# A change to a kernel

A Trainium2 kernel in raw Bass. Each change is traced through the code before it is run; then its result is given, and at the end why.

## The inputs

From the reference program:

~~~python
kernel_name = 'mk_conv_seq_d1_conv_nhwc256_f00ea6'
~~~

The reference program's inputs, by name, type and shape:

~~~text
x: float32 [16, 64, 64, 256]
L0_conv_qkv_w: float32 [256, 768]
L0_conv_qkv_b: float32 [768]
L0_conv_proj_w: float32 [256, 256]
L0_conv_proj_b: float32 [256]
L0_conv_n1_w: float32 [256]
L0_conv_n1_b: float32 [256]
L0_conv_n2_w: float32 [256]
L0_conv_n2_b: float32 [256]
L0_conv_mlp_w1: float32 [256, 512]
L0_conv_mlp_b1: float32 [512]
L0_conv_mlp_w2: float32 [512, 256]
L0_conv_mlp_b2: float32 [256]
~~~

## The kernel

This version passes the check below. Parts that the changes do not touch are left out, as marked.

~~~python
from contextlib import ExitStack
import numpy as np
import concourse.bass as bass
from concourse import mybir
ALU = mybir.AluOpType
ACT = mybir.ActivationFunctionType
F32 = mybir.dt.float32
F16 = mybir.dt.float16
BF16 = mybir.dt.bfloat16
U32 = mybir.dt.uint32
AX = mybir.AxisListType
P = 128
IMAGES, SIDE, C = 16, 64, 256
HEADS = 8
HD = C // HEADS
HID = 2 * C
G = C // P
PAIRS = HEADS // 2
TS = 8
WIN = TS + 2
NK = WIN * WIN
NQ = TS * TS
TILES = SIDE // TS
BPI = SIDE // TS
BANDS = IMAGES * BPI
TOK = TS * SIDE
XROWS = WIN
XTOK = XROWS * SIDE
PITCH = SIDE + 2
PADTOK = XROWS * PITCH
HALF = TILES // 2 * NK
VW = 2 * HD + 1
MT = HID // P
WS = 16.0
INV = 1.0 / WS
M0 = 32
MASKED_Q, MASKED_K = -32768.0, 32768.0
KPAD = P - NK
SIGN, MAGNITUDE = 0x80000000, 0x7FFFFFFF
N_LOADS = 16 + 2 * PAIRS
# ... lines 41 to 48 stand in the diff
    ident = np.eye(P, dtype=np.float32)
    ident_ws = np.eye(P, dtype=np.float32) * np.float32(WS)
    marks = np.zeros((P, WIN, WIN), np.float32)
    for r in range(WIN):
        marks[r, r, :] = MASKED_K
        marks[WIN + r, :, r] = MASKED_K
    marks = marks.reshape(P, 1, NK)
    key_scores = np.repeat(marks, PAIRS, axis=1)
    key_probs = np.concatenate([key_scores, np.zeros((P, PAIRS, KPAD), np.float32)], axis=2)
    for p in range(PAIRS):
        key_probs[[M0 + p, M0 + PAIRS + p], p, :NK] = -1.0
    query = np.zeros((BPI, 2 * WIN, TILES, 2, TS, TS), np.float32)
# ... lines 61 to 80 left out
def build(nc, x, qkv_w, qkv_b, proj_w, proj_b, n1_w, n1_b, n2_w, n2_b, mlp_w1, mlp_b1, mlp_w2, mlp_b2,
# ... lines 82 to 84 left out
    with ExitStack() as ctx:
        def sb(name, shape, dt):
            return ctx.enter_context(nc.sbuf_tensor(name, shape, dt))
        def sem(name):
            return ctx.enter_context(nc.semaphore(name))
        ps = ctx.enter_context(nc.psum_tensor("ps", [P, 8, 512], F32))
        ident = sb("ident", [P, P], F32)
        ident_ws = sb("ident_ws", [P, P], F32)
# ... lines 93 to 95 left out
        ones16 = sb("ones16", [P, TOK], F16)
# ... lines 97 to 101 left out
        wproj_hi, wproj_lo = sb("wproj_hi", [P, 2, C], F16), sb("wproj_lo", [P, 2, C], F16)
        w1_hi, w1_lo = sb("w1_hi", [P, G, HID], F16), sb("w1_lo", [P, G, HID], F16)
        w2_hi, w2_lo = sb("w2_hi", [P, MT, C], F16), sb("w2_lo", [P, MT, C], F16)
# ... lines 105 to 107 left out
        b1_in, b1 = sb("b1_in", [P, MT], F32), sb("b1", [P, MT], F32)
        bqk_in, bqk = sb("bqk_in", [P, 2 * G], F32), sb("bqk", [P, 2 * G], F32)
        bias = sb("bias", [P, 2 * C], F16)
        xin = [sb(f"xin{i}", [P, XTOK // P, C], F32) for i in range(2)]
        xT = [sb(f"xT{i}", [P, G, XROWS, PITCH], F32) for i in range(2)]
        a_hi = [sb(f"a_hi{i}", [P, G, TILES * NK + KPAD], F16) for i in range(2)]
        a_lo = [sb(f"a_lo{i}", [P, G, TILES * NK + KPAD], F16) for i in range(2)]
        k_hi = [sb(f"k_hi{i}", [P, G, TILES * NK + KPAD], F16) for i in range(2)]
        k_lo = [sb(f"k_lo{i}", [P, G, TILES * NK + KPAD], F16) for i in range(2)]
        q_hi = [sb(f"q_hi{i}", [P, G, TILES, 4, NQ], F16) for i in range(2)]
        q_lo = [sb(f"q_lo{i}", [P, G, TILES, 4, NQ], F16) for i in range(2)]
        qmask = [sb(f"qmask{i}", [P, TILES, P], BF16) for i in range(2)]
        o_hi = [sb(f"o_hi{i}", [P, 2, TOK], F16) for i in range(2)]
        o_lo = [sb(f"o_lo{i}", [P, 2, TOK], F16) for i in range(2)]
        v_hi = [sb(f"v_hi{i}", [P, PAIRS, VW], F16) for i in range(2)]
        v_lo = [sb(f"v_lo{i}", [P, PAIRS, VW], F16) for i in range(2)]
# ... lines 124 to 129 left out
        o_norm = [sb(f"o_norm{i}", [P, PAIRS, HD], F32) for i in range(2)]
        ln1_s, ln1_u = sb("ln1_s", [P, G * PADTOK], F32), sb("ln1_u", [P, G * PADTOK], F32)
        ln2_s, ln2_u = sb("ln2_s", [P, G * TOK], F32), sb("ln2_u", [P, G * TOK], F32)
        h = [sb(f"h{i}", [P, G, TOK], F32) for i in range(2)]
        b_hi, b_lo = sb("b_hi", [P, G, TOK], F16), sb("b_lo", [P, G, TOK], F16)
        g32 = sb("g32", [P, MT, TOK], F32)
        g_hi, g_lo = sb("g_hi", [P, MT, TOK], F16), sb("g_lo", [P, MT, TOK], F16)
# ... lines 137 to 147 left out
        pe_x, pe_q, pe_k, pe_proj, pe_m1, pe_m2 = (sem("pe_" + s) for s in ("x", "q", "k", "proj", "m1", "m2"))
        pe_s, pe_v, pe_max, pe_st, pe_av, pe_ot = (sem("pe_" + s) for s in ("s", "v", "max", "st", "av", "ot"))
        xT_ready, h_ready, abs1, abs2, sum1, sum2 = (sem("dve_" + s) for s in ("xT", "h", "abs1", "abs2", "sum1", "sum2"))
        asinh1, asinh2, a_hi_ready, b_hi_ready = (sem("dve_" + s) for s in ("asinh1", "asinh2", "a_hi", "b_hi"))
        q_lo_ready, k_lo_ready, g_hi_ready = (sem("dve_" + s) for s in ("q_lo", "k_lo", "g_hi"))
        max32_ready, max_hi_ready, max_ready = (sem("dve_" + s) for s in ("max32", "max_hi", "max"))
        v_lo_ready, maxrow_ready = sem("dve_v_lo"), sem("dve_maxrow")
        recip_ready, norm_ready, o_lo_ready = (sem("dve_" + s) for s in ("recip", "norm", "o_lo"))
        sq1, ln1a, root1, log1, sq2, ln2a, root2, log2 = (
            sem("act_" + s) for s in ("sq1", "ln1a", "root1", "log1", "sq2", "ln2a", "root2", "log2"))
        q_hi_ready, k_hi_ready, gelu_ready, y_ready = (sem("act_" + s) for s in ("q_hi", "k_hi", "gelu", "y"))
        v_hi_ready, prob_ready, p_hi_ready, o_hi_ready = (sem("act_" + s) for s in ("v_hi", "prob", "p_hi", "o_hi"))
        a_lo_ready, b_lo_ready, g_lo_ready, p_lo_ready = (sem("pool_" + s) for s in ("a_lo", "b_lo", "g_lo", "p_lo"))
        block = ctx.enter_context(nc.Block())
        def flat(t):
            return t[:].rearrange("p g r c -> p (g r c)")
        def flat2(t):
            return t[:].rearrange("p g n -> p (g n)")
# ... lines 166 to 172 stand in the diff
            return max(t * per + n, 0) if isinstance(t, int) else t * per + n
        def run(eng, step):
            step(-1, 1, False, True, False, False)
            step(0, 0, True, True, False, False)
            step(1, 1, True, True, True, False)
            with eng.Fori(0, (BANDS - 4) // 2) as i:
                step(i * 2 + 2, 0, True, True, True, True)
                step(i * 2 + 3, 1, True, True, True, True)
            step(BANDS - 2, 0, True, True, True, True)
            step(BANDS - 1, 1, True, False, True, True)
            step(BANDS, 0, False, False, True, True)
            step(BANDS + 1, 1, False, False, False, True)
        def window(t, g, c):
            return t[:, g, NK * c:NK * c + P]
        def keys(t, g, half):
            return t[:, g, half * HALF:(half + 1) * HALF]
        def by_window(t, g):
            return t[:, g, 0:TILES * NK].rearrange("p (c r j) -> p c r j", r=WIN, j=WIN)
        def in_windows(u, g):
            a = u[:, g * PADTOK:(g + 1) * PADTOK]
            return bass.AP(a.tensor, a.offset, [list(a.ap[0]), [TS, TILES], [PITCH, WIN], [1, WIN]])
        @block.sync
        def _(sp):
# ... lines 196 to 220 left out
            def load_edge_x(t, par):
# ... lines 222 to 226 left out
                for slot in (beyond, beside):
                    at = slot * SIDE
                    sp.dma_start(xin[par][at % P:at % P + SIDE, at // P, :], x_rows[edge:edge + SIDE]).then_inc(edge_in, 16)
# ... lines 230 to 235 left out
            def store_y(t, par):
                for n in range(2):
                    sp.wait_ge(y_ready, signals(t, 2, n + 1))
# ... lines 239 to 256 left out
            sp.wait_ge(pe_x, signals(BANDS - 2, 4, 0))
            load_edge_x(BANDS - 1, 1)
            sp.wait_ge(pe_st, signals(BANDS - 2, TILES, 0))
# ... lines 260 to 262 left out
            for n in range(2):
                sp.wait_ge(y_out[n], 16 * BANDS)
# ... lines 265 to 269 left out
        def _(pe):
            D = [ps[:, n, :] for n in range(3)]
            def mm(o, a, b, start=False, stop=False):
                return pe.matmul(o, a, b, start=start, stop=stop, skip_group_check=True)
            def three(o, a_parts, b_parts, start, stop):
                (ah, al), (bh, bl) = a_parts, b_parts
                mm(o, ah, bh, start=start)
                mm(o, ah, bl)
                return mm(o, al, bh, stop=stop)
# ... lines 279 to 284 left out
            for e in range(2):
                for p in range(PAIRS):
                    for g in range(G):
                        a = 2 * C + (2 * p + e) * HD
                        mm(ps[HD * p:HD * p + HD, 1 + e, 0:1], wqkv[:, g, a:a + HD], n1b[:, g:g + 1],
                           start=(g == 0), stop=(g == 1))
            for m in range(MT):
                for g in range(G):
                    s = mm(ps[:, 3, m:m + 1], w1[:, g, m * P:(m + 1) * P], n2b[:, g:g + 1],
# ... lines 294 to 296 left out
            for e in range(2):
                s = mm(ps[0:1, 4, 0:C], bv[:, e:e + 1], wproj[:, e, :], start=(e == 0), stop=(e == 1))
            s.then_inc(setup_pe, 1)
            pe.wait_ge(setup_v, V_ALL)
# ... lines 301 to 332 stand in the diff
                s.then_inc(pe_k, 1)
            def projection(t, par):
# ... lines 335 to 395 stand in the diff
                    s = mm(ps[:, B_S, p * NK:(p + 1) * NK],
                           q_hi[par][:, g, c, 2 * (p % 2):2 * (p % 2) + 2, :].rearrange("p h q -> p (h q)"),
                           k_hi[par][:, g, NK * c:NK * (c + 1)], stop=True)
# ... lines 399 to 408 stand in the diff
                if exists(t, c - 2):
                    pe.wait_ge(p_hi_ready, signals(t, TILES, c - 1))
                for g in range(G):
                    o = ps[:, B_ST + c % 2, g * 256:(g + 1) * 256]
                    three(o, [window(k[par], g, c) for k in (k_hi, k_lo)],
                          [q[par][:, g, c].rearrange("p h q -> p (h q)") for q in (q_hi, q_lo)], g == 0, False)
            def max_rows(t, c):
                pe.wait_ge(max_ready, signals(t, TILES, c + 1))
                pe.transpose(ps[:, B_S, PAIRS * NK:PAIRS * NK + P // 2].bitcast(BF16), maxima[c % 2][:], ident16[:]).then_inc(pe_max, 1)
            def mask_t(t, par, c):
                pe.wait_ge(maxrow_ready, signals(t, TILES, c + 1))
                for p in range(PAIRS):
                    s = mm(ps[:, B_ST + c % 2, p * P:(p + 1) * P], key_probs[:, p, :], qmask[par][:, c, :], stop=True)
                s.then_inc(pe_st, 1)
            def weighted(t, c):
# ... lines 424 to 430 stand in the diff
                    ph, pl = (q[b][0:NK, p * P:(p + 1) * P] for q in (p_hi, p_lo))
                    s = three(o, (ph, pl), (v_hi[b][0:NK, p, :], v_lo[b][0:NK, p, :]), p == 0, True)
# ... lines 433 to 481 stand in the diff
            def zero(ap, value=0.0):
                v.memset(ap, value).then_inc(zeroed, 1)
            for t_ in (*q_hi, *q_lo):
                zero(t_[:].rearrange("p g c h q -> p (g c h q)").bitcast(U32), 0)
            for t_ in qmask:
                zero(t_[:].rearrange("p c q -> p (c q)").bitcast(U32), 0)
            for t_ in xT:
                zero(flat(t_))
            for t_ in maxima:
                zero(t_[:])
            for t_ in v_lo:
# ... lines 493 to 530 left out
            link(v.tensor_scalar(bqk[:, 0:G], bqk[:, 0:G], WS * HD ** -0.5, None, ALU.mult))
            link(v.tensor_scalar(bqk[:, G:2 * G], bqk[:, G:2 * G], WS, None, ALU.mult))
            v.wait_ge(setup_pe, 2)
            link(v.tensor_tensor(brow[:, 0:C], brow_in[:, 0:C], ps[0:1, 4, 0:C], ALU.add))
            link(v.tensor_scalar(brow[:, 0:C], brow[:, 0:C], WS, None, ALU.mult))
            link(v.tensor_scalar(brow[:, C:2 * C], brow_in[:, C:2 * C], WS, None, ALU.mult))
            link(v.tensor_copy(bias[0:1, :], brow[:, :]))
            link(v.tensor_tensor(brow[:, :], brow[:, :], bias[0:1, :], ALU.subtract))
            link(v.tensor_copy(brow16, brow))
            link(v.tensor_copy(bias[32:33, :], brow16))
            link(v.tensor_tensor(brow, brow, brow16, ALU.subtract))
# ... lines 542 to 553 stand in the diff
            def with_sign(out, sign_of, log, s):
# ... lines 555 to 579 stand in the diff
                v.wait_ge(pe_s, signals(t, TILES, c + 1))
                v.tensor_reduce(max32[b][:], ps[:, B_S, 0:PAIRS * NK].rearrange("p (a k) -> p a k", k=NK),
                                AX.X, ALU.max).then_inc(max32_ready, 1)
                v.wait_ge(max32_ready, signals(t, TILES, c + 1))
                v.tensor_copy(maxima[b][:, M0:M0 + PAIRS], max32[b][:]).then_inc(max_hi_ready, 1)
                v.wait_ge(max_hi_ready, signals(t, TILES, c + 1))
                v.tensor_tensor(maxima[b][:, M0 + PAIRS:M0 + 2 * PAIRS], max32[b][:], maxima[b][:, M0:M0 + PAIRS],
                                ALU.subtract).then_inc(max_ready, 1)
            def v_low(t, c):
# ... lines 589 to 595 stand in the diff
                r = slice(M0, M0 + 2 * PAIRS)
                v.tensor_copy(qmask[par][r, c, :],
                              ps[r, B_S, PAIRS * NK:PAIRS * NK + P // 2].bitcast(BF16)).then_inc(maxrow_ready, 1)
            def o_low(t, par, c):
                v.wait_ge(o_hi_ready, signals(t, TILES, c + 1))
                v.tensor_tensor(o_tile(o_lo[par], c), ps_ot(), o_tile(o_hi[par], c), ALU.subtract).then_inc(o_lo_ready, 1)
            def normalise(t, c):
                b = c % 2
                av = ps[:, B_AV, 0:PAIRS * VW].rearrange("p (a w) -> p a w", w=VW)
                v.wait_ge(pe_av, signals(t, TILES, c + 1))
                v.reciprocal(recip[b][:], av[:, :, 2 * HD:VW]).then_inc(recip_ready, 1)
                v.wait_ge(recip_ready, signals(t, TILES, c + 1))
                for e in range(2):
                    r = slice(NQ * e, NQ * e + NQ)
# ... lines 610 to 670 stand in the diff
            act.wait_ge(zeroed, N_ZERO)
            act.wait_ge(setup_v, V_ALL)
            log_exp_set, gelu_set = "natural_log_exp_and_others", "gelu_and_others"
            act.preload_act_table_set(log_exp_set)
            def square_log(s, of, sq, ln, t):
                act.activation(s, of, ACT.Square).then_inc(sq, 1)
                act.wait_ge(sq, signals(t, 1, 1))
                act.activation(s, s, ACT.Ln, bias=1.0).then_inc(ln, 1)
# ... lines 679 to 704 stand in the diff
                if c == 0:
                    act.wait_ge(pe_proj, signals(t - 1, 2, 0))
                act.activation(o_tile(o_hi[par], c), ps_ot(), ACT.Copy).then_inc(o_hi_ready, 1)
            def probabilities(t, c):
                b = c % 2
                act.wait_ge(pe_st, signals(t, TILES, c + 1))
                if exists(t, c - 2):
# ... lines 712 to 770 stand in the diff
                                               ALU.subtract).then_inc(a_lo_ready, 1)
                    if c == 7 and post:
                        for m in range(MT):
                            pool.wait_ge(g_hi_ready, signals(t - 1, MT, m + 1))
                            pool.tensor_tensor(g_lo[:, m, :], g32[:, m, :], g_hi[:, m, :], ALU.subtract).then_inc(g_lo_ready, 1)
                    if att:
                        pool.wait_ge(p_hi_ready, signals(t, TILES, c + 1))
                        if exists(t, c - 2):
                            pool.wait_ge(pe_av, signals(t, TILES, c - 1))
                        b = c % 2
                        pool.tensor_tensor(p_lo[b][0:NK], prob[b][0:NK], p_hi[b][0:NK], ALU.subtract).then_inc(p_lo_ready, 1)
# ... lines 782 to 796 left out
~~~

## The check

Each version is built for the chip and then run in the instruction-level simulator with its race detector on. The run must end, and the outputs must be finite and agree with the reference within bounds. A version can fail by a data race, a semaphore race, a deadlock, NaN or inf, wrong values, a read of memory that it has not written, or a refusal by the build. The simulator fills memory that was never written with NaN and refuses most reads of bytes that still belong to an earlier tile.

## Change 1, to the kernel above

~~~diff
--- before.py
+++ after.py
@@ -41,8 +41,14 @@
 N_ZERO = 24
 V_BV, V_ALL = 1, 30
 B_S, B_ST, B_V, B_AV = 3, 4, 6, 7
+OT_COLS = slice(3 * P, 4 * P)
+P_BANK = [1, 2]
+X_BANK = [0, 1, 2, 0]
+OUT_BANK = [0, 1]
+IN_BANK = [2, 0, 1, 2]
+Q_BANK = [0, 1]
+K_PARTS = [(0, 0), (1, 0), (0, 1), (1, 1)]
 K_BANK = [2, 0, 1, 2]
-V_COLS, OT_COLS = slice(0, C), slice(C, C + P)
 def bfloat16_bits(a):
     return (np.ascontiguousarray(a, np.float32).view(np.uint32) >> 16).astype(np.uint16)
 def constants():
@@ -166,7 +172,7 @@
         def o_tile(o, c):
             return o[:].rearrange("p e (i c j) -> p e c i j", c=TILES, j=TS)[:, :, c % TILES]
         def ps_ot():
-            return ps[:, B_V, OT_COLS].rearrange("p (e i j) -> p e i j", e=2, j=TS)
+            return ps[:, B_AV, OT_COLS].rearrange("p (e i j) -> p e i j", e=2, j=TS)
         def exists(t, c):
             return not isinstance(t, int) or 0 <= TILES * t + c < TILES * BANDS
         def signals(t, per, n):
@@ -301,32 +307,38 @@
             def x_transposes(t, par, post):
                 pe.wait_ge(x_in[par], x_count(t, par))
                 for n in range(4):
-                    bank = (2 + n) % 3
+                    bank = X_BANK[n]
                     if n == 0:
-                        pe.wait_ge(k_lo_ready, signals(t - 1, 4, 4))
+                        pe.wait_ge(y_ready, signals(t - 3, 2, 1))
                     elif n == 3:
                         pe.wait_ge(xT_ready, signals(t, 4, 1))
                     elif post:
                         pe.wait_ge(h_ready, signals(t - 2, 2, n))
+                    else:
+                        pe.wait_ge(k_lo_ready, signals(t - 1, 4, 2 + n))
                     g = n % 2
                     for k in range(4) if n < 2 else [4]:
                         s = pe.transpose(D[bank][:, (k % 4) * P:(k % 4 + 1) * P],
                                          xin[par][:, k, g * P:(g + 1) * P], ident[:])
                     s.then_inc(pe_x, 1)
-            def q_product(t, par, g, post):
+            def q_product(t, par, g):
                 pe.wait_ge(a_hi_ready, signals(t, G, G))
                 pe.wait_ge(a_lo_ready, signals(t, G, G))
-                if post:
-                    pe.wait_ge(gelu_ready, signals(t - 2, MT, 2 + g))
-                else:
-                    pe.wait_ge(xT_ready, signals(t, 4, 2 + g))
+                pe.wait_ge(gelu_ready, signals(t - 2, MT, 2 + g))
                 for kg in range(G):
                     ws = [w[:, kg, g * P:(g + 1) * P] for w in (wqkv_hi, wqkv_lo)]
                     tok = [by_window(a[par], kg)[:, :, 1:1 + TS, 1:1 + TS] for a in (a_hi, a_lo)]
-                    s = three(D[g], ws, tok, kg == 0, kg == G - 1)
+                    s = three(D[Q_BANK[g]], ws, tok, kg == 0, kg == G - 1)
                 s.then_inc(pe_q, 1)
-            def k_product(t, par, g, half):
-                o = D[K_BANK[2 * g + half]][:, 0:HALF]
+            def k_product(t, par, n):
+                if n == 0:
+                    pe.wait_ge(gelu_ready, signals(t - 2, MT, MT))
+                elif n == 3:
+                    pe.wait_ge(k_lo_ready, signals(t, 4, 1))
+                else:
+                    pe.wait_ge(q_lo_ready, signals(t, HEADS, 4 * n))
+                g, half = K_PARTS[n]
+                o = D[K_BANK[n]][:, 0:HALF]
                 for kg in range(G):
                     ws = [w[:, kg, C + g * P:C + (g + 1) * P] for w in (wqkv_hi, wqkv_lo)]
                     s = three(o, ws, [keys(a[par], kg, half) for a in (a_hi, a_lo)], kg == 0, kg == G - 1)
@@ -335,61 +347,53 @@
                 pe.wait_ge(o_hi_ready, signals(t, TILES, TILES))
                 pe.wait_ge(o_lo_ready, signals(t, TILES, TILES))
                 for g in range(G):
-                    if isinstance(t, int) and t == BANDS - 1:
-                        pe.wait_ge(gelu_ready, signals(t - 1, MT, 2 + g))
-                    else:
-                        pe.wait_ge(k_lo_ready, signals(t + 1, 4, 2 + g))
-                    mm(D[g], bias[:, g * P:(g + 1) * P], ones16[:], start=True)
+                    if not isinstance(t, int) or t < BANDS - 1:
+                        pe.wait_ge(k_lo_ready, signals(t + 1, 4, 3 + g))
+                    o = D[P_BANK[g]]
+                    mm(o, bias[:, g * P:(g + 1) * P], ones16[:], start=True)
                     for e in range(2):
-                        s = three(D[g], [w[:, e, g * P:(g + 1) * P] for w in (wproj_hi, wproj_lo)],
-                                  [o[par][:, e, :] for o in (o_hi, o_lo)], False, e == 1)
+                        s = three(o, [w[:, e, g * P:(g + 1) * P] for w in (wproj_hi, wproj_lo)],
+                                  [o_[par][:, e, :] for o_ in (o_hi, o_lo)], False, e == 1)
                     s.then_inc(pe_proj, 1)
-            def mlp_in(t, pre, fin):
+            def mlp_in(t, m, pre):
                 pe.wait_ge(b_hi_ready, signals(t, 1, 1))
                 pe.wait_ge(b_lo_ready, signals(t, 1, 1))
-                for m in range(MT):
-                    if m == 0:
-                        if pre:
-                            pe.wait_ge(xT_ready, signals(t + 2, 4, 4))
-                        else:
-                            pe.wait_ge(k_lo_ready, signals(BANDS - 1, 4, 4))
-                            pe.wait_ge(gelu_ready, signals(t - 1, MT, MT))
-                    elif m == 3:
-                        pe.wait_ge(gelu_ready, signals(t, MT, 1))
-                    elif fin:
-                        pe.wait_ge(y_ready, signals(t - 1, 2, m))
-                    else:
-                        pe.wait_ge(xT_ready, signals(t + 2, 4, 1 + m))
-                    bank = (2 + m) % 3
-                    for g in range(G):
-                        s = three(D[bank], [w[:, g, m * P:(m + 1) * P] for w in (w1_hi, w1_lo)],
-                                  [b[:, g, :] for b in (b_hi, b_lo)], g == 0, g == G - 1)
-                    s.then_inc(pe_m1, 1)
-            def mlp_out(t, par, n, pre, post):
-                if pre:
-                    pe.wait_ge(xT_ready, signals(t + 3, 4, 2 + n))
-                elif post:
-                    pe.wait_ge(h_ready, signals(t + 1, 2, 1 + n))
-                else:
-                    pe.wait_ge(gelu_ready, signals(t, MT, 2 + n))
+                if m == 3:
+                    pe.wait_ge(gelu_ready, signals(t, MT, 1))
+                elif m == 2:
+                    pe.wait_ge(y_ready, signals(t - 1, 2, 2))
+                elif pre:
+                    pe.wait_ge(xT_ready, signals(t + 2, 4, 3 + m))
+                elif m == 1:
+                    pe.wait_ge(y_ready, signals(t - 1, 2, 1))
+                for g in range(G):
+                    s = three(D[IN_BANK[m]], [w[:, g, m * P:(m + 1) * P] for w in (w1_hi, w1_lo)],
+                              [b[:, g, :] for b in (b_hi, b_lo)], g == 0, g == G - 1)
+                s.then_inc(pe_m1, 1)
+            def mlp_out(t, par, n, k, pre, post):
+                if n == 1 and k == 0 and pre:
+                    pe.wait_ge(xT_ready, signals(t + 3, 4, 2))
+                elif n == 1 and k == 0 and post:
+                    pe.wait_ge(h_ready, signals(t + 1, 2, 1))
                 pe.wait_ge(g_hi_ready, signals(t, MT, MT))
                 pe.wait_ge(g_lo_ready, signals(t, MT, MT))
-                for k in range(2):
-                    tok = slice((2 * n + k) * P, (2 * n + k + 1) * P)
-                    o = D[n][:, k * C:(k + 1) * C]
-                    mm(o, ones16[:, 0:P], bias[:, C:2 * C], start=(k == 0))
-                    for m in range(MT):
-                        three(o, [g_[:, m, tok] for g_ in (g_hi, g_lo)], [w[:, m, :] for w in (w2_hi, w2_lo)],
-                              False, False)
-                    for g in range(G):
-                        s = mm(o[:, g * P:(g + 1) * P], h[par][:, g, tok], ident_ws[:], stop=True)
+                tok = slice((2 * n + k) * P, (2 * n + k + 1) * P)
+                o = D[OUT_BANK[n]][:, k * C:(k + 1) * C]
+                mm(o, ones16[:, 0:P], bias[:, C:2 * C], start=(k == 0))
+                for m in range(MT):
+                    three(o, [g_[:, m, tok] for g_ in (g_hi, g_lo)], [w[:, m, :] for w in (w2_hi, w2_lo)],
+                          False, False)
+                for g in range(G):
+                    s = mm(o[:, g * P:(g + 1) * P], h[par][:, g, tok], ident_ws[:], stop=True)
                 s.then_inc(pe_m2, 1)
             def scores(t, par, c):
                 pe.wait_ge(maxrow_ready, signals(t, TILES, c))
                 if c == 0:
                     pe.wait_ge(mask_in[par], mask_count(t, par))
+                    pe.wait_ge(k_lo_ready, signals(t, 4, 2))
+                    pe.wait_ge(q_lo_ready, signals(t, HEADS, HEADS))
+                if c == 3:
                     pe.wait_ge(k_lo_ready, signals(t, 4, 4))
-                    pe.wait_ge(q_lo_ready, signals(t, HEADS, HEADS))
                 mm(ps[:, B_S, 0:PAIRS * NK], qmask[par][:, c, :], key_scores[:].rearrange("p a k -> p (a k)"), start=True)
                 for p in range(PAIRS):
                     g = p // 2
@@ -399,10 +403,8 @@
                 s.then_inc(pe_s, 1)
             def values(t, par, c):
                 pe.wait_ge(v_lo_ready, signals(t, TILES, c))
-                if exists(t, c - 3):
-                    pe.wait_ge(o_lo_ready, signals(t, TILES, c - 2))
                 for g in range(G):
-                    s = three(ps[:, B_V, V_COLS], [window(a[par], g, c) for a in (a_hi, a_lo)],
+                    s = three(ps[:, B_V, 0:C], [window(a[par], g, c) for a in (a_hi, a_lo)],
                               [w[:, g, 2 * C:3 * C] for w in (wqkv_hi, wqkv_lo)], g == 0, g == G - 1)
                 s.then_inc(pe_v, 1)
             def scores_t(t, par, c):
@@ -424,7 +426,7 @@
                 pe.wait_ge(p_lo_ready, signals(t, TILES, c + 1))
                 pe.wait_ge(v_lo_ready, signals(t, TILES, c + 1))
                 if exists(t, c - 1):
-                    pe.wait_ge(norm_ready, signals(t, TILES, c))
+                    pe.wait_ge(o_lo_ready, signals(t, TILES, c))
                 b = c % 2
                 for p in range(PAIRS):
                     o = ps[:, B_AV, p * VW:(p + 1) * VW]
@@ -433,49 +435,50 @@
                 s.then_inc(pe_av, 1)
             def turn(t, c):
                 pe.wait_ge(norm_ready, signals(t, TILES, c + 1))
-                if exists(t, c + 2):
-                    pe.wait_ge(v_lo_ready, signals(t, TILES, c + 3))
-                if exists(t, c - 1):
-                    pe.wait_ge(o_lo_ready, signals(t, TILES, c))
-                pe.transpose(ps[:, B_V, OT_COLS], o_norm[c % 2][:].rearrange("p a d -> p (a d)"), ident[:]
+                pe.transpose(ps[:, B_AV, OT_COLS], o_norm[c % 2][:].rearrange("p a d -> p (a d)"), ident[:]
                              ).then_inc(pe_ot, 1)
             def step(t, par, att, pre, post, fin):
                 new = old = 1 - par
                 for c in range(TILES):
-                    if att:
-                        scores(t, par, c)
-                        scores_t(t, par, c)
-                        values(t, par, c)
-                        max_rows(t, c)
-                    if c == 2 and post:
-                        projection(t - 1, old)
-                    if c == 2 and pre:
-                        x_transposes(t + 1, new, post)
-                    if c in (3, 4) and fin:
-                        mlp_out(t - 2, par, c - 3, pre, post)
-                    if c == 5 and post:
-                        mlp_in(t - 1, pre, fin)
-                    if c == 6 and pre:
-                        q_product(t + 1, new, 0, post)
-                        q_product(t + 1, new, 1, post)
-                        if post:
-                            pe.wait_ge(gelu_ready, signals(t - 1, MT, MT))
-                        else:
-                            pe.wait_ge(xT_ready, signals(t + 1, 4, 4))
-                        k_product(t + 1, new, 0, 0)
-                    if c == 7 and pre:
-                        pe.wait_ge(q_lo_ready, signals(t + 1, HEADS, 4))
-                        k_product(t + 1, new, 0, 1)
-                        pe.wait_ge(q_lo_ready, signals(t + 1, HEADS, HEADS))
-                        k_product(t + 1, new, 1, 0)
-                        pe.wait_ge(k_lo_ready, signals(t + 1, 4, 1))
-                        k_product(t + 1, new, 1, 1)
+                    ahead = (t, par, c + 1) if c + 1 < TILES else (t + 1, new, 0)
+                    more = att if c + 1 < TILES else pre
                     if att:
                         mask_t(t, par, c)
+                    if more:
+                        scores(*ahead)
                     if exists(t, c - 1):
                         weighted(t, c - 1)
-                    if exists(t, c - 2):
-                        turn(t, c - 2)
+                    if att:
+                        values(t, par, c)
+                    if c == 0 and fin:
+                        mlp_out(t - 2, par, 0, 0, pre, post)
+                        mlp_out(t - 2, par, 0, 1, pre, post)
+                    if c == 1 and post:
+                        projection(t - 1, old)
+                    if c == 1 and pre:
+                        x_transposes(t + 1, new, post)
+                    if c in (2, 3) and fin:
+                        mlp_out(t - 2, par, 1, c - 2, pre, post)
+                    if c == 4 and post:
+                        for m in range(3):
+                            mlp_in(t - 1, m, pre)
+                    if c == 5 and post:
+                        mlp_in(t - 1, 3, pre)
+                    if c == 5 and pre:
+                        q_product(t + 1, new, 0)
+                    if c == 6 and pre:
+                        q_product(t + 1, new, 1)
+                        k_product(t + 1, new, 0)
+                        k_product(t + 1, new, 1)
+                    if c == 7 and pre:
+                        k_product(t + 1, new, 2)
+                        k_product(t + 1, new, 3)
+                    if more:
+                        max_rows(ahead[0], ahead[2])
+                    if exists(t, c - 1):
+                        turn(t, c - 1)
+                    if more:
+                        scores_t(*ahead)
             run(pe, step)
         @block.vector
         def _(v):
@@ -542,12 +545,12 @@
             link(v.tensor_copy(bias[64:65, :], brow[:, :]))
             assert count[0] == V_ALL, count[0]
             def h_from_projection(t, par):
-                v.wait_ge(pe_m2, signals(t - 1, 2, 0))
+                v.wait_ge(pe_m2, signals(t - 1, 4, 0))
                 for g in range(G):
                     v.wait_ge(pe_proj, signals(t, 2, g + 1))
                     v.scalar_tensor_tensor(
                         out=h[par][:, g, :].rearrange("p (i j) -> p i j", j=SIDE),
-                        in0=ps[:, g, :].rearrange("p (i j) -> p i j", j=SIDE), scalar=INV,
+                        in0=ps[:, P_BANK[g], :].rearrange("p (i j) -> p i j", j=SIDE), scalar=INV,
                         in1=xT[par][:, g, 1:1 + TS, 1:1 + SIDE], op0=ALU.mult, op1=ALU.add).then_inc(h_ready, 1)
             def magnitude(out, of, s):
                 v.tensor_single_scalar(out.bitcast(U32), of.bitcast(U32), MAGNITUDE, ALU.bitwise_and).then_inc(s, 1)
@@ -555,25 +558,26 @@
                 v.scalar_tensor_tensor(out=out.bitcast(U32), in0=sign_of.bitcast(U32), scalar=SIGN, in1=log.bitcast(U32),
                                        op0=ALU.bitwise_and, op1=ALU.bitwise_or).then_inc(s, 1)
             def x_from_transposes(t, par):
+                v.wait_ge(h_ready, signals(t - 2, 2, 2))
                 for n in range(4):
                     v.wait_ge(pe_x, signals(t, 4, n + 1))
                     rows = slice(0, TS) if n < 2 else slice(TS, XROWS)
                     size = (rows.stop - rows.start) * SIDE
                     v.tensor_copy(xT[par][:, n % 2, rows, 1:1 + SIDE],
-                                  ps[:, (2 + n) % 3, 0:size].rearrange("p (i j) -> p i j", j=SIDE)).then_inc(xT_ready, 1)
-            def q_low(t, par):
-                for g in range(G):
-                    for n in range(4):
-                        v.wait_ge(q_hi_ready, signals(t, HEADS, 4 * g + n + 1))
-                        r = slice(HD * n, HD * n + HD)
-                        v.scalar_tensor_tensor(
-                            out=q_lo[par][r, g, :, n, :], in0=ps[r, g, :].rearrange("p (c q) -> p c q", q=NQ),
-                            scalar=bqk[r, g:g + 1], in1=q_hi[par][r, g, :, n, :],
-                            op0=ALU.add, op1=ALU.subtract).then_inc(q_lo_ready, 1)
-            def k_low(t, par, g, half):
-                v.wait_ge(k_hi_ready, signals(t, 4, 2 * g + half + 1))
+                                  ps[:, X_BANK[n], 0:size].rearrange("p (i j) -> p i j", j=SIDE)).then_inc(xT_ready, 1)
+            def q_low(t, par, g):
+                for n in range(4):
+                    v.wait_ge(q_hi_ready, signals(t, HEADS, 4 * g + n + 1))
+                    r = slice(HD * n, HD * n + HD)
+                    v.scalar_tensor_tensor(
+                        out=q_lo[par][r, g, :, n, :], in0=ps[r, Q_BANK[g], :].rearrange("p (c q) -> p c q", q=NQ),
+                        scalar=bqk[r, g:g + 1], in1=q_hi[par][r, g, :, n, :],
+                        op0=ALU.add, op1=ALU.subtract).then_inc(q_lo_ready, 1)
+            def k_low(t, par, n):
+                g, half = K_PARTS[n]
+                v.wait_ge(k_hi_ready, signals(t, 4, n + 1))
                 v.scalar_tensor_tensor(
-                    out=keys(k_lo[par], g, half), in0=ps[:, K_BANK[2 * g + half], 0:HALF], scalar=bqk[:, G + g:G + g + 1],
+                    out=keys(k_lo[par], g, half), in0=ps[:, K_BANK[n], 0:HALF], scalar=bqk[:, G + g:G + g + 1],
                     in1=keys(k_hi[par], g, half), op0=ALU.add, op1=ALU.subtract).then_inc(k_lo_ready, 1)
             def tile_maximum(t, c):
                 b = c % 2
@@ -589,7 +593,7 @@
                 v.wait_ge(v_hi_ready, signals(t, TILES, c + 1))
                 b = c % 2
                 v.scalar_tensor_tensor(
-                    out=v_lo[b][0:NK, :, 0:2 * HD], in0=ps[0:NK, B_V, V_COLS].rearrange("p (a d) -> p a d", d=2 * HD),
+                    out=v_lo[b][0:NK, :, 0:2 * HD], in0=ps[0:NK, B_V, 0:C].rearrange("p (a d) -> p a d", d=2 * HD),
                     scalar=INV, in1=v_hi[b][0:NK, :, 0:2 * HD], op0=ALU.mult, op1=ALU.subtract).then_inc(v_lo_ready, 1)
             def maxima_to_mask(t, par, c):
                 v.wait_ge(pe_max, signals(t, TILES, c + 1))
@@ -610,61 +614,69 @@
                     s = v.tensor_tensor(o_norm[b][r], av[r, :, HD * e:HD * e + HD],
                                         recip[b][r].to_broadcast([NQ, PAIRS, HD]), ALU.mult)
                 s.then_inc(norm_ready, 1)
+            def g_high(t, m):
+                v.wait_ge(pe_m2, signals(t, 4, 0))
+                v.wait_ge(gelu_ready, signals(t, MT, m + 1))
+                v.tensor_copy(g_hi[:, m, :], g32[:, m, :]).then_inc(g_hi_ready, 1)
             def step(t, par, att, pre, post, fin):
                 new = old = 1 - par
                 for c in range(TILES):
+                    ahead = (t, par, c + 1) if c + 1 < TILES else (t + 1, new, 0)
+                    more = att if c + 1 < TILES else pre
+                    if more:
+                        tile_maximum(ahead[0], ahead[2])
+                    if exists(t, c - 1):
+                        normalise(t, c - 1)
                     if att:
-                        tile_maximum(t, c)
-                    if exists(t, c - 3):
-                        o_low(t, par if c >= 3 else old, c - 3)
-                    if att:
-                        maxima_to_mask(t, par, c)
                         v_low(t, c)
+                    if c == 1 and post:
+                        h_from_projection(t - 1, old)
+                    if c == 1 and pre:
+                        x_from_transposes(t + 1, new)
                     if c == 2 and post:
-                        h_from_projection(t - 1, old)
-                        v.wait_ge(h_ready, signals(t - 1, 2, 2))
-                        v.wait_ge(b_lo_ready, signals(t - 1, 1, 0))
-                        magnitude(ln2_u[:], flat2(h[old]), abs2)
-                    if c == 2 and pre:
-                        x_from_transposes(t + 1, new)
-                    if c == 3 and post:
                         v.wait_ge(abs2, signals(t - 1, 1, 1))
                         v.wait_ge(root2, signals(t - 1, 1, 1))
                         v.tensor_tensor(ln2_u[:], ln2_u[:], ln2_s[:], ALU.add).then_inc(sum2, 1)
-                    if c == 3 and pre:
-                        v.wait_ge(xT_ready, signals(t + 1, 4, 4))
-                        v.wait_ge(a_lo_ready, signals(t + 1, G, 0))
-                        magnitude(ln1_u[:], flat(xT[new]), abs1)
-                    if c == 4 and pre:
-                        v.wait_ge(abs1, signals(t + 1, 1, 1))
-                        v.wait_ge(root1, signals(t + 1, 1, 1))
-                        v.tensor_tensor(ln1_u[:], ln1_u[:], ln1_s[:], ALU.add).then_inc(sum1, 1)
-                    if c == 5 and pre:
-                        v.wait_ge(log1, signals(t + 1, 1, 1))
-                        with_sign(ln1_u[:], flat(xT[new]), ln1_s[:], asinh1)
-                        v.wait_ge(asinh1, signals(t + 1, 1, 1))
-                        for g in range(G):
-                            v.tensor_copy(by_window(a_hi[new], g), in_windows(ln1_u, g)).then_inc(a_hi_ready, 1)
-                    if c == 6 and pre:
-                        q_low(t + 1, new)
-                        k_low(t + 1, new, 0, 0)
-                    if c == 7 and post:
-                        v.wait_ge(pe_m2, signals(t - 1, 2, 0))
-                        for m in range(MT):
-                            v.wait_ge(gelu_ready, signals(t - 1, MT, m + 1))
-                            v.tensor_copy(g_hi[:, m, :], g32[:, m, :]).then_inc(g_hi_ready, 1)
-                    if c == 7 and pre:
-                        k_low(t + 1, new, 0, 1)
-                        k_low(t + 1, new, 1, 0)
-                        k_low(t + 1, new, 1, 1)
-                    if exists(t, c - 1):
-                        normalise(t, c - 1)
                     if c == 3 and post:
                         v.wait_ge(log2, signals(t - 1, 1, 1))
                         with_sign(ln2_u[:], flat2(h[old]), ln2_s[:], asinh2)
                         v.wait_ge(asinh2, signals(t - 1, 1, 1))
                         v.wait_ge(pe_m1, signals(t - 1, MT, 0))
                         v.tensor_copy(flat2(b_hi), ln2_u[:]).then_inc(b_hi_ready, 1)
+                    if c == 5 and pre:
+                        q_low(t + 1, new, 0)
+                    if c == 6 and pre:
+                        q_low(t + 1, new, 1)
+                        k_low(t + 1, new, 0)
+                        k_low(t + 1, new, 1)
+                    if c == 7 and pre:
+                        k_low(t + 1, new, 2)
+                        k_low(t + 1, new, 3)
+                    if more:
+                        maxima_to_mask(ahead[0], ahead[1], ahead[2])
+                    if exists(t, c - 1):
+                        o_low(t, par if c >= 1 else old, c - 1)
+                    if c == 1 and post:
+                        v.wait_ge(h_ready, signals(t - 1, 2, 2))
+                        v.wait_ge(b_lo_ready, signals(t - 1, 1, 0))
+                        magnitude(ln2_u[:], flat2(h[old]), abs2)
+                    if c == 2 and pre:
+                        v.wait_ge(xT_ready, signals(t + 1, 4, 4))
+                        v.wait_ge(a_lo_ready, signals(t + 1, G, 0))
+                        magnitude(ln1_u[:], flat(xT[new]), abs1)
+                    if c == 3 and pre:
+                        v.wait_ge(abs1, signals(t + 1, 1, 1))
+                        v.wait_ge(root1, signals(t + 1, 1, 1))
+                        v.tensor_tensor(ln1_u[:], ln1_u[:], ln1_s[:], ALU.add).then_inc(sum1, 1)
+                    if c == 4 and pre:
+                        v.wait_ge(log1, signals(t + 1, 1, 1))
+                        with_sign(ln1_u[:], flat(xT[new]), ln1_s[:], asinh1)
+                        v.wait_ge(asinh1, signals(t + 1, 1, 1))
+                        for g in range(G):
+                            v.tensor_copy(by_window(a_hi[new], g), in_windows(ln1_u, g)).then_inc(a_hi_ready, 1)
+                    if c == 6 and post:
+                        for m in range(MT):
+                            g_high(t - 1, m)
             run(v, step)
         @block.scalar
         def _(act):
@@ -679,26 +691,26 @@
             def root(s, ln, rt, t):
                 act.wait_ge(ln, signals(t, 1, 1))
                 act.activation(s, s, ACT.Exp, scale=0.5).then_inc(rt, 1)
-            def q_high(t, par):
-                for g in range(G):
-                    act.wait_ge(pe_q, signals(t, 2, g + 1))
-                    for n in range(4):
-                        r = slice(HD * n, HD * n + HD)
-                        act.activation(q_hi[par][r, g, :, n, :], ps[r, g, :].rearrange("p (c q) -> p c q", q=NQ),
-                                       ACT.Identity, bias=bqk[r, g:g + 1]).then_inc(q_hi_ready, 1)
-            def k_high(t, par, g, half):
-                act.wait_ge(pe_k, signals(t, 4, 2 * g + half + 1))
-                act.activation(keys(k_hi[par], g, half), ps[:, K_BANK[2 * g + half], 0:HALF],
+            def q_high(t, par, g):
+                act.wait_ge(pe_q, signals(t, 2, g + 1))
+                for n in range(4):
+                    r = slice(HD * n, HD * n + HD)
+                    act.activation(q_hi[par][r, g, :, n, :], ps[r, Q_BANK[g], :].rearrange("p (c q) -> p c q", q=NQ),
+                                   ACT.Identity, bias=bqk[r, g:g + 1]).then_inc(q_hi_ready, 1)
+            def k_high(t, par, n):
+                g, half = K_PARTS[n]
+                act.wait_ge(pe_k, signals(t, 4, n + 1))
+                act.activation(keys(k_hi[par], g, half), ps[:, K_BANK[n], 0:HALF],
                                ACT.Identity, bias=bqk[:, G + g:G + g + 1]).then_inc(k_hi_ready, 1)
             def result(t, n):
-                act.wait_ge(pe_m2, signals(t, 2, n + 1))
+                act.wait_ge(pe_m2, signals(t, 4, 2 * n + 2))
                 act.wait_ge(y_out[n], signals(t, 16, 0))
-                act.activation(flat2(y[n]), ps[:, n, :], ACT.Copy, scale=INV).then_inc(y_ready, 1)
+                act.activation(flat2(y[n]), ps[:, OUT_BANK[n], :], ACT.Copy, scale=INV).then_inc(y_ready, 1)
             def v_high(t, c):
                 act.wait_ge(pe_v, signals(t, TILES, c + 1))
                 if exists(t, c - 2):
                     act.wait_ge(pe_av, signals(t, TILES, c - 1))
-                act.activation(v_hi[c % 2][0:NK, :, 0:2 * HD], ps[0:NK, B_V, V_COLS].rearrange("p (a d) -> p a d", d=2 * HD),
+                act.activation(v_hi[c % 2][0:NK, :, 0:2 * HD], ps[0:NK, B_V, 0:C].rearrange("p (a d) -> p a d", d=2 * HD),
                                ACT.Copy, scale=INV).then_inc(v_hi_ready, 1)
             def o_high(t, par, c):
                 act.wait_ge(pe_ot, signals(t, TILES, c + 1))
@@ -712,59 +724,65 @@
                     act.wait_ge(p_lo_ready, signals(t, TILES, c - 1))
                 act.activation(prob[b][0:NK], ps[0:NK, B_ST + b, :], ACT.Exp, scale=INV * INV).then_inc(prob_ready, 1)
                 act.activation(p_hi[b][0:NK], ps[0:NK, B_ST + b, :], ACT.Exp, scale=INV * INV).then_inc(p_hi_ready, 1)
+            def gelus(t):
+                act.preload_act_table_set(gelu_set)
+                act.wait_ge(g_lo_ready, signals(t, MT, 0))
+                for m in range(MT):
+                    act.wait_ge(pe_m1, signals(t, MT, m + 1))
+                    act.activation(g32[:, m, :], ps[:, IN_BANK[m], :], ACT.Gelu, bias=b1[:, m:m + 1],
+                                   scale=INV).then_inc(gelu_ready, 1)
+                act.preload_act_table_set(log_exp_set)
             def step(t, par, att, pre, post, fin):
                 new = old = 1 - par
                 for c in range(TILES):
-                    if exists(t, c - 3):
-                        o_high(t, par if c >= 3 else old, c - 3)
                     if att:
+                        probabilities(t, c)
                         v_high(t, c)
-                    if c == 2 and post:
+                    if c == 1 and post:
                         act.wait_ge(h_ready, signals(t - 1, 2, 2))
                         act.wait_ge(asinh2, signals(t - 1, 1, 0))
                         square_log(ln2_s[:], flat2(h[old]), sq2, ln2a, t - 1)
+                    if c == 2 and post:
                         root(ln2_s[:], ln2a, root2, t - 1)
-                    if c == 3 and pre:
+                    if c == 5 and pre:
+                        q_high(t + 1, new, 0)
+                    if c == 6 and pre:
+                        q_high(t + 1, new, 1)
+                        k_high(t + 1, new, 0)
+                        k_high(t + 1, new, 1)
+                    if c == 7 and pre:
+                        k_high(t + 1, new, 2)
+                        k_high(t + 1, new, 3)
+                    if exists(t, c - 1):
+                        o_high(t, par if c >= 1 else old, c - 1)
+                    if c == 0 and fin:
+                        result(t - 2, 0)
+                    if c == 2 and pre:
                         act.wait_ge(xT_ready, signals(t + 1, 4, 4))
                         act.wait_ge(asinh1, signals(t + 1, 1, 0))
                         square_log(ln1_s[:], flat(xT[new]), sq1, ln1a, t + 1)
-                    if c == 3 and post:
+                    if c == 2 and post:
                         act.wait_ge(sum2, signals(t - 1, 1, 1))
                         act.activation(ln2_s[:], ln2_u[:], ACT.Ln).then_inc(log2, 1)
-                    if c == 4 and pre:
+                    if c == 2 and pre:
                         root(ln1_s[:], ln1a, root1, t + 1)
-                    if c in (4, 5) and fin:
-                        result(t - 2, c - 4)
-                    if c == 5 and post:
-                        act.preload_act_table_set(gelu_set)
-                        act.wait_ge(g_lo_ready, signals(t - 1, MT, 0))
-                        for m in range(MT):
-                            act.wait_ge(pe_m1, signals(t - 1, MT, m + 1))
-                            act.activation(g32[:, m, :], ps[:, (2 + m) % 3, :], ACT.Gelu, bias=b1[:, m:m + 1],
-                                           scale=INV).then_inc(gelu_ready, 1)
-                        act.preload_act_table_set(log_exp_set)
-                    if c == 6 and pre:
-                        q_high(t + 1, new)
-                        k_high(t + 1, new, 0, 0)
-                    if c == 7 and pre:
-                        k_high(t + 1, new, 0, 1)
-                        k_high(t + 1, new, 1, 0)
-                        k_high(t + 1, new, 1, 1)
-                    if att:
-                        probabilities(t, c)
-                    if c == 4 and pre:
+                    if c == 3 and fin:
+                        result(t - 2, 1)
+                    if c == 3 and pre:
                         act.wait_ge(sum1, signals(t + 1, 1, 1))
                         act.activation(ln1_s[:], ln1_u[:], ACT.Ln).then_inc(log1, 1)
+                    if c == 4 and post:
+                        gelus(t - 1)
             run(act, step)
         @block.gpsimd
         def _(pool):
             def step(t, par, att, pre, post, fin):
                 new = 1 - par
                 for c in range(TILES):
-                    if c == 4 and post:
+                    if c == 3 and post:
                         pool.wait_ge(b_hi_ready, signals(t - 1, 1, 1))
                         pool.tensor_tensor(flat2(b_lo), ln2_u[:], flat2(b_hi), ALU.subtract).then_inc(b_lo_ready, 1)
-                    if c == 5 and pre:
+                    if c == 4 and pre:
                         for g in range(G):
                             pool.wait_ge(a_hi_ready, signals(t + 1, G, g + 1))
                             pool.tensor_tensor(by_window(a_lo[new], g), in_windows(ln1_u, g), by_window(a_hi[new], g),
~~~

### Trace

**Step 1. Hunks in order.**
- Constants: `P_BANK=[1,2]`, `X_BANK=[0,1,2,0]`, `OUT_BANK=[0,1]`, `IN_BANK=[2,0,1,2]`, `Q_BANK`, `K_PARTS`. `OT_COLS` becomes 384:512.
- `ps_ot` moves from bank 6 to bank 7.
- PE products: new banks and waits. `mlp_out` signals `pe_m2` four times a band.
- `scores` waits for half the keys, then all at c=3. `values` loses its `o_lo_ready` wait. `weighted` waits for `o_lo_ready`. `turn` loses two waits.
- PE step: scores, max and scores_t run one tile ahead, and turn lags by one.
- Vector: same shift, `q_low` and `k_low` by part, `g_high`.
- Scalar: `probabilities` moves before `v_high`; `gelus`.
- Pool: b_lo at c=3, a_lo at c=4.

**Step 2. Bank 7 shared by AV and OT.** AV takes 4*65 = 260 columns and OT takes 384:512, so the bytes are disjoint. Can engines collide in the bank, or a `start` spoil a group? `weighted(c)` writes, and `normalise(c)` reads after `pe_av`. `turn(c)` waits `norm_ready` c+1, `o_high` waits `pe_ot`, and `o_low` waits `o_hi_ready`. `weighted(c+1)` waits `signals(t, TILES, c)` with c+1 in place of c, which is o_low(c). All accesses form one chain. The transpose comes after the four AV groups are finished and read, so the bits it changes belong to no open group; the next p==0 matmul clears the bank again.

**Step 3. Bank 6.** It now holds only V. `values(c)` waits `v_lo_ready` c, so v_low(c-1) has read it, and v_low had waited for v_high. The removed wait guarded OT, which has left this bank.

**Step 4. Banks 0, 1, 2 in a middle step T=10.** PE order and the previous reader of each bank:
- c0 mlp_out(8,0), bank 0: last held K part 1 of band 10. scores(10,0), issued in step 9, waited `k_lo_ready` 42, which covers it.
- c1 projection(9), banks 1 and 2: K parts 2 and 3 of band 10. Waits are 43 and 44.
- x_transposes(11): n=0 bank 0 waits y_ready(8) first; n=1 bank 1 waits h_ready(9) first; n=2 bank 2 waits the second; n=3 bank 0 waits xT first.
- c2, c3 mlp_out(8,1), bank 1: waits xT_ready(11) second. k=0 clears the bank and k=1 overwrites the other columns.
- c4 mlp_in(9): m=0 bank 2 after xT third; m=1 bank 0 after xT fourth; m=2 bank 1 after y_ready(8) second. At c5, m=3 bank 2 follows gelu 1.
- q_product(11): bank 0 after gelu 2, bank 1 after gelu 3.
- k_product: n=0 bank 2 after gelu 4; n=1 bank 0 after q_lo 4; n=2 bank 1 after q_lo 8; n=3 bank 2 after k_lo 1.
Every reuse names its reader.

**Step 5. Ends of that table.** T=-1 and T=0: non-post transposes n=1 and n=2 wait k_lo 3 and 4 of band T; bank 0 at T=0 is covered by scores(0,0). The q and k products follow a_hi, hence all four xT copies. T=1: m=2 waits y count 0, but m=0 already waited xT third, which covers bank 1. T=127: mlp_in m=0 has no bank wait, yet b_hi needs both h copies from banks 1 and 2. T=128: projection(127) has no bank wait, but mlp_out(126,0) before it waited g_hi, hence every gelu. mlp_in m=1 waits y(126) first. T=129: g_hi(127) covers both output banks.

**Step 6. Half keys.** Do early scores read unfinished keys? Parts 0 and 1 are half 0 for g=0 and g=1, columns 0:400. scores_t(2) reads 200:328. scores_t(3) reads 300:428, across the half, but follows `if c == 3: pe.wait_ge(k_lo_ready, signals(t, 4, 4))`. All q parts are awaited at c=0. k_low parts 2 and 3 write columns 400:800, disjoint from what scores_t(T+1,0) reads at the end of c7.

**Step 7. Probabilities before v_high.** Formerly v_high's `pe_av` wait came first and also protected `p_hi[b]`. Does the write for tile c now race weighted(c-2)? `probabilities` waits `pe_st` c+1, from mask_t(c). On PE, weighted(c-2) is issued in slot c-1, ahead of mask_t(c), and the TensorE page says MATMULs complete in program order. The wait therefore covers that read. The prob buffer is protected by the `p_lo_ready` wait, and Pool awaits `pe_av` itself.

**Step 8. Banks 3, 4, 5.** scores(c+1) waits for maxima_to_mask(c), which follows tile_maximum(c). scores_t(c+1) waits `p_hi_ready` c, prob(c-1), the last reader of that bank. mask_t(c+1) adds before another start there. maxima rows 32:40 of a stale qmask meet zeros in `key_scores`, and qmask was zeroed initially.

**Step 9. SBUF reuse.** h(T-1) is written after `pe_m2` 4(T-2), all of mlp_out(T-3). xT(T+1) waits h_ready(T-1). `g_high(T-1)` waits `pe_m2` 4(T-1), all of mlp_out(T-2), and g_lo follows g_hi. o_hi tile 0 waits pe_proj up to T-2. o_norm(c) follows pe_av(c), issued after turn(c-1). a_hi(T+1) follows v_low(T-1,7). `result` waits counts 2 and 4, matching two signals per n.

**Step 10. Deadlock walk.** c0: ACT runs prob(0), v_high(0), o_high(T-1,7), result; PE reaches turn before c1 needs y_ready. c1: DVE h copies wait for projection, which needs only c0's o_lo. c2: ACT gives root2 before o_high, DVE gives sum2, then ACT log2. root1 and sum1 meet at c3, log1 at c3, a_hi at c4. gelus in ACT slot 4 waits for m=3 in PE slot 5. PE reaches it through weighted(4), needing prob(4), v_high(4) and o_high(3), all issued before gelus; Pool's p_lo(4) follows a_lo, which needs only log1. At c7 scores(T+1,0) needs k_lo 2 and maxrow from DVE slot 6. No cycle appears.

**Step 11. Edges and unseen lines.** T=-1 issues scores(0,0) at c=7, and DVE matches it with tile_maximum(0,0) and maxima_to_mask. T=127 has `more` false at c=7 on both. exists(128,-1) holds and exists(128,0) does not, giving one last weighted, turn and o_low. `mask_count` and the SP loop are left out; the printed last load waits `pe_st` 8*126, met in step 125, so a mask needed at c7 of the step before its band is not blocked by that wait.

**Step 12. Weighing.** No fault was found. The riskiest access is ACT's overwrite of `p_hi` ahead of v_high, closed by `act.wait_ge(pe_st, signals(t, TILES, c + 1))` with PE order. The residual risk is in the omitted SP lines. The forecast is a pass.

Verdict before the run: it passes the check (chance of passing: 88 in 100).

### Result

The version passed the check.

## Why change 1 passed

A near version failed with a data race:

~~~text
RaceCondition: Single-core race (core 0)
WRITE(xT0) without proper synchronization with prior op READ(xT0) which is DVE instruction #185, but this WRITE is only synchronized with DVE instructions through #181.
Prior Instruction I-3988 : DVE TensorScalarPtr wait:S[pe_proj]>=1 out=[dt.float32@h0_set:[[1024, 128], [1, 512]]] in=[dt.float32@ps_set+512:[[4096, 128], [1, 512]], 0.0625, dt.float32@xT0_set+67:[[1320, 128], [66, 8], [1, 64]]] op0=AluOpType.mult reverse0=False op1=AluOpType.add reverse1=False apply_transpose=False is_tensor_scalar_addr=False is_scalar_tensor_tensor=True is_tensor_tensor_scan=False negate_second_output=False  update:S[dve_h]++1
[cut]
~~~

From that version to this one:

~~~diff
--- before.py
+++ after.py
@@ -559,4 +559,5 @@
                                        op0=ALU.bitwise_and, op1=ALU.bitwise_or).then_inc(s, 1)
             def x_from_transposes(t, par):
+                v.wait_ge(h_ready, signals(t - 2, 2, 2))
                 for n in range(4):
                     v.wait_ge(pe_x, signals(t, 4, n + 1))
~~~

The exposed place is `xT`. In step T, at `c == 1`, the vector queue issues `h_from_projection(t - 1, old)`, which reads `xT[old]`. It then issues `x_from_transposes(t + 1, new)`, which overwrites the same buffer because `new = old`.

Before change 1, `v.wait_ge(h_ready, signals(t - 1, 2, 2))` stood between the two calls. The change moves that wait behind `maxima_to_mask`, too late for this pair. The added `v.wait_ge(h_ready, signals(t - 2, 2, 2))` restores it: for band T+1 it counts both reads of band T-1.

Waiting for `pe_x` does not cover the first two copies. Transpose n=0 now waits `y_ready`, and n=1 waits only for the first `h_ready` of band T-1, while its copy overwrites g=1, which the second read uses. Only n=2 waits for both.

The near version lacks just that line. Its message names a READ of `xT0` by #185 with `wait:S[pe_proj]>=1` at offset 67, so band 0, g=0, while the WRITE is synchronised only through #181. The writing instruction is cut; likely it is the n=0 copy of band 2.

The deciding rule, that a vector write needs proper synchronization with an earlier vector read of the same bytes, comes from the message. The Trainium skill measures a same-engine read-after-write as unsafe, not this write-after-read. Harm on a chip was not run.

The trace in hindsight. The forecast was right. Step 9 decided it: "xT(T+1) waits h_ready(T-1)", though without saying that reader and writer share an engine or that the old wait had moved. Step 12 ranked `p_hi` riskiest instead.

Step 10, "which needs only c0's o_lo": `projection` also waits `o_hi_ready` and `k_lo_ready` of band T at 3 and 4, and follows `weighted(T,0)` on its queue. Step 10, "which needs only log1": a_lo waits `a_hi_ready`, issued in DVE slot 4 after `v_low(4)`, `maxima_to_mask` of tile 5 and `o_low(3)`. Neither makes a cycle.

Step 11 guessed that the left-out lines after the `pe_st` wait load the mask. The pass settles, in the simulator, the doubt about the omitted SP lines.

To carry over. When a change reorders work on one vector queue, check each semaphore wait that used to sit between a read and a later overwrite of the same buffer, and confirm that the overwrite's first instruction still has a path to that read.
